# A change to a kernel

A Trainium2 kernel in raw Bass. Each change is traced through the code before it is run; then its result is given, and at the end why.

## The inputs

The reference program's inputs, by name, type and shape:

~~~text
x: float32 [32, 128, 32, 32]
L0_conv_gamma: float32 [128]
L0_conv_beta: float32 [128]
L0_conv_w_in: float32 [256, 128]
L0_conv_b_in: float32 [256]
L0_conv_w_ih: float32 [512, 256]
L0_conv_b_ih: float32 [512]
L0_conv_w_hh: float32 [512, 512]
L0_conv_b_hh: float32 [512]
L0_conv_w_out: float32 [128, 512]
L0_conv_b_out: float32 [128]
L0_ffn_router_w: float32 [128, 8]
L0_ffn_router_b: float32 [8]
L0_ffn_expert_w: float32 [8, 128, 128]
L0_ffn_expert_b: float32 [8, 128]
L1_conv_kernel: float32 [128, 9, 1, 128]
L1_conv_bias: float32 [128]
L1_ffn_W: float32 [128, 128]
L1_ffn_V: float32 [128, 128]
L1_ffn_gamma: float32 [128]
L1_ffn_beta: float32 [128]
~~~

## The kernel

This version passes the check below. Parts that the changes do not touch are left out, as marked.

~~~python
import concourse.bass as bass
from concourse import mybir
from contextlib import ExitStack
F32R = mybir.dt.float32r
F32 = mybir.dt.float32
BF16 = mybir.dt.bfloat16
U32 = mybir.dt.uint32
ALU = mybir.AluOpType
ACT = mybir.ActivationFunctionType
B, C, HH, WW = 32, 128, 32, 32
L = HH * WW
STEPS = 4
TOK = STEPS * B
GROUPS = L // STEPS
PER_ROW = WW // STEPS
IMGS = B // PER_ROW
RIN, RH = 256, 512
KI, KH = RIN // 128, RH // 128
NE = 8
TAPS, PAD = 9, 4
EPS_C, EPS_T, EPS_BN = 1e-6, 1e-5, 1e-5
LAG = dict(z=0, rnn=1, moe=2, put=3, conv=PER_ROW + 3, ln=PER_ROW + 4, wx=PER_ROW + 5)
def stages_in(slot):
    return frozenset(s for s, lag in LAG.items() if 0 <= slot - lag < GROUPS)
def segments():
    pairs = (GROUPS + max(LAG.values()) + 1) // 2
    kind = [(stages_in(2 * p), stages_in(2 * p + 1), stages_in(2 * p + 2)) for p in range(pairs)]
    out = []
    for p in range(pairs):
        if out and kind[p] == kind[out[-1][0]]:
            out[-1][1] += 1
        else:
            out.append([p, 1])
    return [tuple(x) for x in out]
def metaformer(nc, x, w_inT, b_in, w_ihT, b_ih, w_hhT, b_hh, w_outT, b_out, gamma0, beta0,
               router_w, router_b, expert_w, expert_b, conv_w, conv_b, ffn_w, ffn_vT, gamma1, beta1,
               lt_rows, out):
    ctx = ExitStack()
    with ctx:
        def sb(name, shape, dt=F32):
            return ctx.enter_context(nc.sbuf_tensor(name, shape, dt))
        def sem(name):
            return ctx.enter_context(nc.semaphore(name))
        X = sb("X", [128, B, L])
        XR = sb("XR", [128, 2, L])
        LROW = sb("LROW", [128, 2, WW, B])
        CI = sb("CI", [128, 2, B, WW])
        Y = sb("Y", [128, B, WW])
        WHH = sb("WHH", [128, KH, RH])
        WIH = sb("WIH", [128, KI, RH])
        WIN = sb("WIN", [128, RIN])
        WINS = sb("WINS", [128, RIN])
        WOUT = sb("WOUT", [128, KH, C])
        EWH, EWL = (sb(n, [128, NE * C], F32R) for n in ("EWH", "EWL"))
        RW = sb("RW", [128, NE])
        CW = sb("CW", [128, TAPS * C])
        FW = sb("FW", [128, C])
        FWT = sb("FWT", [128, C])
        VT = sb("VT", [128, C])
        EB = sb("EB", [NE, C])
        RB = sb("RB", [128, NE])
        BIN = sb("BIN", [128, KI])
        ZB = sb("ZB", [128, KI])
        BOUT = sb("BOUT", [128, 1])
        CB = sb("CB", [128, 1])
        G0, B0, G1, B1 = (sb(n, [128, 1]) for n in ("G0", "B0", "G1", "B1"))
        BX = sb("BX", [3 * KH, 128], BF16)
        SEL = sb("SEL", [3 * KH, KH * B], BF16)
        IDRW = sb("IDRW", [128, 128 + NE])
        IDN, RWC = IDRW[:, 0:128], IDRW[:, 128:128 + NE]
        STX = sb("STX", [128, 2, 4, 6])
        MVX = sb("MVX", [128, 4, 4, 2])
        VX, MX0, RX, NX = (sb(n, [128, 4, 4]) for n in ("VX", "MX0", "RX", "NX"))
        IOTA = sb("IOTA", [128, NE])
        NHALF = sb("NHALF", [128, 4])
        WXS = sb("WXS", [128, GROUPS // 2, 6])
# ... lines 77 to 81 left out
        XIN = sb("XIN", [128, 2, TOK])
        TH = sb("TH", [128, KI, TOK])
        INP = sb("INP", [128, 2, KI, TOK])
        HTOK = sb("HTOK", [128, 128])
        H = sb("H", [128, 2, KH, STEPS, B])
        TC = sb("TC", [128, TOK])
        TCH, TCL = (sb(n, [128, TOK], F32R) for n in ("TCH", "TCL"))
        ACC = sb("ACC", [128, C])
        ACC2 = sb("ACC2", [128, C])
        XLT = sb("XLT", [128, C])
        LTOK = sb("LTOK", [128, C])
        T3C = sb("T3C", [128, TOK])
        LC = sb("LC", [128, TOK])
        CC = sb("CC", [128, IMGS, WW + 2 * PAD])
        GP = sb("GP", [128, 128])
        GR = sb("GR", [128, NE])
        GA = sb("GA", [128, NE])
        GB = sb("GB", [128, NE])
        GT = sb("GT", [NE, TOK])
        LG = sb("LG", [128, NE])
        MX = sb("MX", [128, 8])
        IX = sb("IX", [128, 8], U32)
        IXF = sb("IXF", [128, 8])
        EX, DN, G_1, G_2 = (sb(n, [128, 1]) for n in ("EX", "DN", "G_1", "G_2"))
        ST1, ST2, ST3 = (sb(n, [128, 6]) for n in ("ST1", "ST2", "ST3"))
        MV1, MV2, MV3 = (sb(n, [128, 2]) for n in ("MV1", "MV2", "MV3"))
        V1, V2, V3, V0, V4 = (sb(n, [128, 1]) for n in ("V1", "V2", "V3", "V0", "V4"))
        R1, R2, R3 = (sb(n, [128, 1]) for n in ("R1", "R2", "R3"))
        bank = [ctx.enter_context(nc.psum_tensor(f"bank{i}", [128, 512], F32)) for i in range(8)]
        bPRE = bank[0:2]
        EPS_BANKS = [bank[2], bank[3]]
        bZ, bC, bT, bM = bank[4], bank[5], bank[6], bank[7]
        WXSF = WXS[:, :, :].rearrange("p t s -> p (t s)")
        BRA = WXSF[0:1, 0:RH]
        BRB = INP[0:1, :, :, :].rearrange("p a k n -> p (a k n)")
        BHI = WXSF[0:1, 512:768].bitcast(BF16)
        BMID = XIN[0:1, :, :].rearrange("p a n -> p (a n)").bitcast(BF16)
        CEN = HTOK
        BLO = TH[0:1, :, :].rearrange("p k n -> p (k n)").bitcast(BF16)
        STAT0 = H[:, 0, :, :, :].rearrange("p k s b -> p (k s b)")[:, 0:64 * 6].rearrange("p (t s) -> p t s", s=6)
        FWS, FWST = T3C, LC
        XS = CI[:, :, :, :].rearrange("p a b w -> p (a b w)").rearrange("p (u n) -> p u n", u=4)
        XT = LROW[:, :, :, :].rearrange("p a w b -> p (a w b)").rearrange("p (u n) -> p u n", u=4)
        EWRAW = Y[:, :, :].rearrange("p b w -> p (b w)")
        XF = X[:, :, :].rearrange("p b l -> p (b l)")
        YS = Y[:, :, :].rearrange("p b w -> p (b w)").rearrange("p (w b) -> p w b", w=WW)
        x_ld = [sem(f"x_ld{i}") for i in range(4)]
        w_ld = sem("w_ld")
        b3_ld = sem("b3_ld")
        consts = sem("consts")
        pool_own, dve_own = sem("pool_own"), sem("dve_own")
        (tin_ps, mvx_ready, rx_ready, xt_ready, tout_ps, x_ready, norm_done, ewc_ps, ewc_sb, mv0_ready, r0_ready, zb_ps, sh0_ready,
         zb_ready, ys_zero, fwt_ps, fwt_sb) = (sem(n) for n in (
             "tin_ps", "mvx_ready", "rx_ready", "xt_ready", "tout_ps", "x_ready", "norm_done", "ewc_ps", "ewc_sb", "mv0_ready", "r0_ready",
             "zb_ps", "sh0_ready", "zb_ready", "ys_zero", "fwt_ps", "fwt_sb"))
        b_split, b_rows = sem("b_split"), sem("b_rows")
        (xin_ready, z_ps, th_ready, inp_ready, pre_ready, tanh_done, ht_ps, h_sb, o_ps, tc_ready, t1_ps, moe_ps,
         mv1_ready, r1_ready, mx_ready, e_ready, g_ready, gt_ps, gt_sb, acc_ps, acc_sb, comb_done, mv2_ready,
         r2_ready, xlt_ready, t23_ps, xl_sb, cc_ready, conv_ps, y_ready, t3c_ready, t4_ps, mv3_ready, r3_ready,
         l_tok, t5_ps, lc_sb, wx_ps, wxs, lrow, spilled, xr_ld) = (sem(n) for n in (
             "xin_ready", "z_ps", "th_ready", "inp_ready", "pre_ready", "tanh_done", "ht_ps", "h_sb", "o_ps", "tc_ready", "t1_ps",
             "moe_ps", "mv1_ready", "r1_ready", "mx_ready", "e_ready", "g_ready", "gt_ps", "gt_sb",
             "acc_ps", "acc_sb", "comb_done", "mv2_ready", "r2_ready", "xlt_ready", "t23_ps", "xl_sb", "cc_ready",
             "conv_ps", "y_ready", "t3c_ready", "t4_ps", "mv3_ready", "r3_ready", "l_tok", "t5_ps", "lc_sb",
             "wx_ps", "wxs", "lrow", "spilled", "xr_ld"))
        (mv4_ready, r4_ready, fws_ready, fwst_ps, fwst_sb, lr_ld, wx2_ps, pre2, y2, added, stored) = (
            sem(n) for n in ("mv4_ready", "r4_ready", "fws_ready", "fwst_ps", "fwst_sb", "lr_ld", "wx2_ps", "pre2",
                             "y2", "added", "stored"))
        stx, mv_own = sem("stx"), sem("mv_own")
        tch_ready, tcl_ready = sem("tch_ready"), sem("tcl_ready")
        (pv1, pv2, pv3, x3_ready, comb, st1, st2, st3, lg, gate, gr_ready, px1, px2) = (sem(n) for n in (
            "pv1", "pv2", "pv3", "x3_ready", "comb", "st1", "st2", "st3", "lg", "gate", "gr_ready", "px1", "px2"))
        SEGS = segments()
        WARM = (512, 512, 384)
        ZERO = INP[:, 0, :, :].rearrange("p k n -> p (k n)").bitcast(BF16)
        weights = [(WHH[:, :, :], w_hhT), (WIH[:, :, :], w_ihT), (WIN[:, :], w_inT), (WOUT[:, :, :], w_outT),
                   (EWRAW, expert_w), (RW[:, :], router_w), (CW[:, :], conv_w), (FW[:, :], ffn_w), (VT[:, :], ffn_vT),
                   (EB[:, :], expert_b), (BIN[:, :], b_in), (BOUT[:, :], b_out), (CB[:, :], conv_b),
                   (G0[:, :], gamma0), (B0[:, :], beta0), (G1[:, :], gamma1), (B1[:, :], beta1),
                   (BRA, b_ih), (BRB, b_hh), (RB[:, :], router_b.partition_broadcast(128))]
        W_LD = 16 * len(weights)
        sp_waits, pool_waits, dve_waits = sem("sp_waits"), sem("pool_waits"), sem("dve_waits")
        def wait_first(eng, s, value, count):
            eng.wait_ge(s, value)
            eng.sem_inc(count, 1)
        block = ctx.enter_context(nc.Block())
        def run(body):
            def over(eng):
                for p0, n in SEGS:
                    def pair(p, base):
                        for s in (0, 1):
                            body(p * 2 + s, s, stages_in(base + s), stages_in(base + s + 1))
                    if n == 1:
                        pair(p0, 2 * p0)
                    else:
                        with eng.Fori(p0, p0 + n) as p:
                            pair(p, 2 * p0)
            return over
        CHUNKS = B * L // 512
        def skewed(eng, first, second, lag):
            for t in range(8):
                first(t, t % 4)
                if t >= lag:
                    second(t - lag, (t - lag) % 4)
            with eng.Fori(2, CHUNKS // 4) as k:
                for u in range(4):
                    first(k * 4 + u, u)
                    second(k * 4 + (u - lag), (u - lag) % 4)
            for t in range(CHUNKS - lag, CHUNKS):
                second(t, t % 4)
        @block.sync
        def _(sp):
            def x_chunk(k, u, first=False):
                if not first:
                    wait_first(sp, tin_ps, (k - 1) * 4 + u + 1, sp_waits)
                sp.dma_start(XS[:, u, :], x[bass.ds((k & 15) * 2 + u // 2, 1), :, 512 * (u % 2):512 * (u % 2) + 512
                                            ].rearrange("b c l -> (b c) l")).then_inc(x_ld[u], 16)
            for u in range(4):
                x_chunk(0, u, first=True)
            with sp.Fori(1, 16) as k:
                for u in range(4):
                    x_chunk(k, u)
            def some_row(r):
                return r & (HH - 1)
            def xr_load(r):
                wait_first(sp, xr_ld, 16 * r, sp_waits)
                sp.dma_start(xr_row(r), x_row(r)).then_inc(xr_ld, 16)
            def xr_row(r):
                return XR[:, bass.ds(r & 1, 1), :].rearrange("p a (b w) -> p (a b) w", b=B)
            def x_row(r):
                return x[:, :, bass.ds(some_row(r) * WW, WW)].rearrange("b c w -> c b w")
            def spill(r):
                wait_first(sp, lrow, PER_ROW * (r + 1), sp_waits)
                wait_first(sp, spilled, 16 * (r + 2), sp_waits)
                sp.dma_start(lt_rows[bass.ds(some_row(r), 1), :, :].rearrange("r c n -> (r c) n"),
                             LROW[:, bass.ds(r & 1, 1), :, :].rearrange("p a w b -> p (a w b)")).then_inc(spilled, 16)
            for r in range(4):
                if r >= 2:
                    wait_first(sp, tc_ready, PER_ROW * (r - 1), sp_waits)
                xr_load(r)
            with sp.Fori(0, HH - 4) as r:
                spill(r)
                wait_first(sp, tc_ready, PER_ROW * (r + 3), sp_waits)
                xr_load(r + 4)
            def lr_load(r):
                wait_first(sp, lr_ld, 16 * r, sp_waits)
                sp.dma_start(XR[:, bass.ds(r & 1, 1), :].rearrange("p a n -> p (a n)"),
                             lt_rows[bass.ds(some_row(r), 1), :, :].rearrange("r c n -> (r c) n")).then_inc(lr_ld, 16)
            for r in range(HH - 4, HH):
                spill(r)
                if r == HH - 4:
                    wait_first(sp, tc_ready, GROUPS, sp_waits)
                    lr_load(0)
                    lr_load(1)
            wait_first(sp, spilled, 16 * (HH + 2), sp_waits)
            def four_rows(q, loads):
                for u in range(loads):
                    wait_first(sp, wx2_ps, 16 * q + 4 * u + 4, sp_waits)
                    lr_load(q * 4 + u + 2)
                wait_first(sp, added, 8 * q + 8, sp_waits)
                sp.dma_start(out[:, :, bass.ds((q & 7) * 4 * WW, 4 * WW)].rearrange("b c l -> c b l"),
                             X[:, :, bass.ds((q & 7) * 4 * WW, 4 * WW)]).then_inc(stored, 16)
            with sp.Fori(0, HH // 4 - 1) as q:
                four_rows(q, 4)
            four_rows(HH // 4 - 1, 2)
            wait_first(sp, stored, 16 * (HH // 4), sp_waits)
        @block.gpsimd
        def _(pool):
            own = [0]
            def link(ins):
                own[0] += 1
                ins.then_inc(pool_own, 1)
                pool.wait_ge(pool_own, own[0])
# ... lines 255 to 257 left out
            pool.wait_ge(consts, 1)
            nc.gpsimd.tensor_scalar(CEN[:, :], IDN, -1.0 / C, None, ALU.add).then_inc(consts, 1)
            for e in range(NE):
                nc.gpsimd.memset(IOTA[:, e:e + 1], float(e)).then_inc(consts, 1)
# ... lines 262 to 267 left out
            nc.gpsimd.memset(GP[:, :], 0.0).then_inc(consts, 1)
            nc.gpsimd.memset(H[:, 1, :, :, :], 0.0).then_inc(consts, 1)
            link(nc.gpsimd.memset(NHALF[:, :], -0.5))
            def rstd(r, v, mv, eps, ready):
                link(nc.gpsimd.tensor_scalar(v[:, :], mv[:, 1:2], eps, None, ALU.add))
                nc.gpsimd.tensor_tensor(r[:, :], v[:, :], NHALF[:, 0:1], ALU.pow).then_inc(ready, 1)
            with pool.Fori(0, CHUNKS // 4) as k:
                for u in range(4):
                    t = k * 4 + u
                    pool.wait_ge(mvx_ready, t + 1)
                    nc.gpsimd.tensor_tensor(RX[:, u, :], VX[:, u, :], NHALF[:, :], ALU.pow).then_inc(px1, 1)
                    pool.wait_ge(px1, t + 1)
                    nc.gpsimd.tensor_tensor(NX[:, u, :], MX0[:, u, :], RX[:, u, :], ALU.mult).then_inc(rx_ready, 1)
            pool.wait_ge(ewc_sb, 3)
            nc.gpsimd.memset(Y[:, :, :], 0.0).then_inc(ys_zero, 1)
            nc.gpsimd.memset(V3[:, :], 0.0).then_inc(spilled, 16)
            nc.gpsimd.memset(V2[:, :], 0.0).then_inc(spilled, 16)
            pool.wait_ge(mv0_ready, 1)
            rstd(R0, V0, MV0, EPS_BN, r0_ready)
            def gather(i, s):
                nc.gpsimd.tensor_copy(XIN[:, s, :].rearrange("p (s b) -> p s b", s=STEPS),
                                      X[:, :, bass.ds((i & (GROUPS - 1)) * STEPS, STEPS)].rearrange("p b s -> p s b")
                                      ).then_inc(xin_ready, 1)
            pool.wait_ge(norm_done, 64)
            pool.wait_ge(b_rows, 16 * 3 * KH)
            gather(0, 0)
            pool.wait_ge(ys_zero, 1)
            def slot(i, s, on, nxt):
                q, l, n, o = i - LAG["conv"], i - LAG["ln"], i - LAG["put"], i - LAG["moe"]
                if "conv" in on:
                    if "put" in on:
                        pool.wait_ge(xl_sb, n)
                    else:
                        pool.wait_ge(xl_sb, GROUPS)
                    pool.wait_ge(conv_ps, q)
                    pool.wait_ge(y_ready, q)
                    b0 = (q & (PER_ROW - 1)) * IMGS
                    row = (q >> 3) & (HH - 1)
                    nc.gpsimd.tensor_tensor(
                        CC[:, :, PAD:PAD + WW],
                        CI[:, :, :, :].rearrange("p a b w -> p (a b) w")[:, bass.ds((row & 1) * B + b0, IMGS), :],
                        Y[:, bass.ds(b0, IMGS), :], ALU.add).then_inc(cc_ready, 1)
                if "z" in nxt:
                    wait_first(pool, z_ps, i, pool_waits)
                    gather(i + 1, 1 - s)
                if "moe" in on:
                    wait_first(pool, tc_ready, o + 1, pool_waits)
                    nc.gpsimd.tensor_copy(TCH[:, :], TC[:, :]).then_inc(tch_ready, 1)
                    pool.wait_ge(tch_ready, o + 1)
                    nc.gpsimd.tensor_tensor(TCL[:, :], TC[:, :], TCH[:, :], ALU.subtract).then_inc(tcl_ready, 1)
                if "ln" in on:
                    wait_first(pool, mv3_ready, l + 1, pool_waits)
                    nc.gpsimd.tensor_scalar(V3[:, :], MV3[:, 1:2], EPS_T, None, ALU.add).then_inc(pv3, 1)
                    pool.wait_ge(pv3, l + 1)
                    nc.gpsimd.tensor_tensor(R3[:, :], V3[:, :], NHALF[:, 0:1], ALU.pow).then_inc(r3_ready, 1)
                if "put" in on:
                    wait_first(pool, mv2_ready, n + 1, pool_waits)
                    nc.gpsimd.tensor_scalar(V2[:, :], MV2[:, 1:2], EPS_C, None, ALU.add).then_inc(pv2, 1)
                    pool.wait_ge(pv2, n + 1)
                    nc.gpsimd.tensor_tensor(R2[:, :], V2[:, :], NHALF[:, 0:1], ALU.pow).then_inc(r2_ready, 1)
                if "moe" in on:
                    wait_first(pool, mv1_ready, o + 1, pool_waits)
                    nc.gpsimd.tensor_scalar(V1[:, :], MV1[:, 1:2], EPS_T, None, ALU.add).then_inc(pv1, 1)
                    pool.wait_ge(pv1, o + 1)
                    nc.gpsimd.tensor_tensor(R1[:, :], V1[:, :], NHALF[:, 0:1], ALU.pow).then_inc(r1_ready, 1)
                if "conv" in on:
                    pool.wait_ge(y_ready, q + 1)
                    pool.wait_ge(t4_ps, q)
                    b0 = (q & (PER_ROW - 1)) * IMGS
                    row = (q >> 3) & (HH - 1)
                    here = X[:, bass.ds(b0, IMGS), bass.ds(row * WW, WW)]
                    t3 = T3C[:, :].rearrange("p (b w) -> p b w", b=IMGS)
                    nc.gpsimd.tensor_tensor(t3, here, Y[:, bass.ds(b0, IMGS), :], ALU.add).then_inc(t3c_ready, 1)
                    wait_first(pool, t3c_ready, q + 1, pool_waits)
                    nc.gpsimd.tensor_copy(here, t3).then_inc(x3_ready, 1)
                if "ln" in on:
                    pool.wait_ge(lc_sb, l + 1)
                    row = (l >> 3) & (HH - 1)
                    wait_first(pool, spilled, 16 * row + 16, pool_waits)
                    nc.gpsimd.tensor_copy(
                        LROW[:, :, :, :].rearrange("p a w b -> p (a w) b")[
                            :, bass.ds((row & 1) * WW, WW), bass.ds((l & (PER_ROW - 1)) * IMGS, IMGS)],
                        LC[:, :].rearrange("p (b w) -> p w b", b=IMGS)).then_inc(lrow, 1)
            run(slot)(pool)
            pool.wait_ge(x3_ready, GROUPS)
            nc.gpsimd.memset(INP[:, 0, :, :], 0.0)
            nc.gpsimd.memset(YS[:, WW - 1, :], 0.0).then_inc(y2, 1)
            pool.wait_ge(mv4_ready, 1)
            rstd(R4, V4, MV4, EPS_BN, r4_ready)
        @block.scalar
        def _(act):
            for dst, src in weights:
                act.dma_start(dst, src).then_inc(w_ld, 16)
            def normed(t, u):
                act.wait_ge(rx_ready, t + 1)
                for j in range(4):
                    last = nc.scalar.activation(XT[:, u, j * 128:(j + 1) * 128], bank[u][:, j * 128:(j + 1) * 128],
                                                ACT.Identity, scale=RX[:, u, j:j + 1], bias=NX[:, u, j:j + 1])
                last.then_inc(xt_ready, 1)
            def evict(t, u):
                act.wait_ge(tout_ps, t + 1)
                nc.scalar.copy(XF[:, bass.ds((t & (CHUNKS - 1)) * 512, 512)], bank[4 + u][:, :]).then_inc(x_ready, 1)
            skewed(act, normed, evict, 2)
            act.wait_ge(b_split, 1)
            for j in range(KH):
                for part, src in enumerate((BHI, BMID, BLO)):
                    act.dma_start(BX[3 * j + part:3 * j + part + 1, :], src[:, j * 128:(j + 1) * 128]).then_inc(b_rows, 16)
            def slot(i, s, on, nxt):
                g, o, n, q, l = i - 1, i - LAG["moe"], i - LAG["put"], i - LAG["conv"], i - LAG["ln"]
                def step(t):
                    if "rnn" in on:
                        act.wait_ge(pre_ready, STEPS * g + t + 1)
                        nc.scalar.activation(HTOK[:, :], bPRE[t % 2][:, 0:128], ACT.Tanh).then_inc(tanh_done, 1)
                    if t == 0 and "put" in on:
                        act.wait_ge(gt_ps, n + 1)
                        nc.scalar.copy(GT[:, :], bM[0:NE, 256:256 + TOK]).then_inc(gt_sb, 1)
                    if "rnn" in on:
                        act.wait_ge(ht_ps, STEPS * g + t + 1)
                        nc.scalar.copy(H[:, 1 - s, :, t, :], bPRE[t % 2][:, 128:256].rearrange("p (k b) -> p k b", k=KH)
                                       ).then_inc(h_sb, 1)
                step(0)
                if "put" in on:
                    act.wait_ge(acc_ps, n + 1)
                    act.wait_ge(t23_ps, n)
                    nc.scalar.copy(ACC[:, :], bT[:, 0:C]).then_inc(acc_sb, 1)
                if "z" in on:
                    act.wait_ge(z_ps, i + 1)
                    act.wait_ge(inp_ready, i)
                    for k in range(KI):
                        last = nc.scalar.activation(TH[:, k, :], bZ[:, k * TOK:(k + 1) * TOK], ACT.Tanh,
                                                    bias=ZB[:, k:k + 1])
                    last.then_inc(th_ready, 1)
                step(1)
                step(2)
                if "conv" in on:
                    act.wait_ge(conv_ps, q + 1)
                    nc.scalar.activation(Y[:, bass.ds((q & (PER_ROW - 1)) * IMGS, IMGS), :],
                                         bC[:, 0:TOK].rearrange("p (b w) -> p b w", b=IMGS), ACT.Relu,
                                         bias=CB[:, 0:1]).then_inc(y_ready, 1)
                if "moe" in on:
                    act.wait_ge(mx_ready, o + 1)
                    nc.scalar.activation(EX[:, :], MX[:, 0:1], ACT.Exp, scale=-1.0, bias=MX[:, 1:2]).then_inc(e_ready, 1)
                step(3)
                if "put" in on:
                    act.wait_ge(t23_ps, n + 1)
                    nc.scalar.copy(X[:, :, bass.ds((n & (GROUPS - 1)) * STEPS, STEPS)].rearrange("p b s -> p s b"),
                                   bC[:, 0:TOK].rearrange("p (s b) -> p s b", s=STEPS))
                    nc.scalar.copy(
                        CI[:, :, :, :].rearrange("p a b w -> p (a b) w")[
                            :, bass.ds(((n >> 3) & 1) * B, B), bass.ds((n & (PER_ROW - 1)) * STEPS, STEPS)
                        ].rearrange("p b s -> p s b"),
                        bC[:, TOK:2 * TOK].rearrange("p (s b) -> p s b", s=STEPS)).then_inc(xl_sb, 1)
                if "ln" in on:
                    act.wait_ge(t5_ps, l + 1)
                    if "wx" in on:
                        act.wait_ge(wx_ps, l)
                        act.wait_ge(lrow, l)
                    nc.scalar.copy(LC[:, :], bC[:, 2 * C:3 * C]).then_inc(lc_sb, 1)
            run(slot)(act)
            act.wait_ge(fwst_sb, 1)
            def row(r, first=False):
                for w in range(WW):
                    if w % 16 == 15 and not (first and w == 15):
                        act.wait_ge(added, 2 * r + w // 16)
                    act.wait_ge(pre2, WW * r + w + 1)
                    nc.scalar.activation(YS[:, w, :], bank[w // 16][:, (w % 16) * B:(w % 16 + 1) * B], ACT.Sigmoid,
                                         bias=SH1[:, 0:1]).then_inc(y2, 1)
            row(0, first=True)
            with act.Fori(1, HH) as r:
                row(r)
        @block.vector
        def _(dve):
            own = [0]
            def link(ins):
                own[0] += 1
                ins.then_inc(dve_own, 1)
                dve.wait_ge(dve_own, own[0])
# ... lines 445 to 451 left out
            def over_channels(t, u):
# ... lines 453 to 463 left out
                nc.vector.tensor_scalar(MX0[:, u, :], MVX[:, u, :, 0], -1.0, None, ALU.mult)
                nc.vector.tensor_scalar(VX[:, u, :], MVX[:, u, :, 1], EPS_C, None, ALU.add).then_inc(mvx_ready, 1)
            def over_tokens(t, u):
                at = t & (CHUNKS - 1)
                dve.wait_ge(x_ready, t + 1)
                nc.vector.bn_stats(STAT0[:, bass.ds(at, 1), :].rearrange("p t s -> p (t s)"),
                                   XF[:, bass.ds(at * 512, 512)]).then_inc(norm_done, 1)
            for t in range(4):
                over_channels(t, t)
# ... lines 473 to 497 left out
            def slot(i, s, on, nxt):
                o, n, l, w = i - LAG["moe"], i - LAG["put"], i - LAG["ln"], i - LAG["wx"]
                if "moe" in on:
                    dve.wait_ge(o_ps, o + 1)
                    dve.wait_ge(xr_ld, 16 * ((o >> 3) + 1))
                    dve.wait_ge(moe_ps, o)
                    src = XR[:, :, :].rearrange("p a (b w) -> p (a b) w", b=B)[
                        :, bass.ds(((o >> 3) & 1) * B, B), bass.ds((o & (PER_ROW - 1)) * STEPS, STEPS)]
                    nc.vector.scalar_tensor_tensor(
                        TC[:, :].rearrange("p (s b) -> p s b", s=STEPS), bM[:, 0:TOK].rearrange("p (s b) -> p s b", s=STEPS),
                        BOUT[:, 0:1], src.rearrange("p b s -> p s b"), ALU.add, ALU.add).then_inc(tc_ready, 1)
                if "z" in on:
                    dve.wait_ge(th_ready, i + 1)
# ... lines 511 to 515 left out
                def experts(es):
                    for e in es:
                        src = EPS_BANKS[e // 4][:, (e % 4) * C:(e % 4 + 1) * C]
                        acc = (ACC, ACC2)[e % 2]
                        if e >= 2:
                            dve.wait_ge(comb, NE * n + e - 1)
                        if e == 1:
                            ins = nc.vector.tensor_scalar(ACC2[:, :], src, GR[:, 1:2], None, ALU.mult)
                        else:
                            ins = nc.vector.scalar_tensor_tensor(acc[:, :], src, GR[:, e:e + 1], acc[:, :], ALU.mult, ALU.add)
                        ins.then_inc(comb, 1)
# ... lines 527 to 538 left out
                if "put" in on:
                    experts(range(4, NE))
                    dve.wait_ge(comb, NE * n + NE)
                    nc.vector.tensor_tensor(ACC[:, :], ACC[:, :], ACC2[:, :], ALU.add).then_inc(comb_done, 1)
                if "ln" in on:
                    dve.wait_ge(r3_ready, l + 1)
                    nc.vector.tensor_scalar(LTOK[:, :], bT[:, 256:256 + C], MV3[:, 0:1], R3[:, 0:1],
                                            ALU.subtract, ALU.mult).then_inc(l_tok, 1)
                if "put" in on:
                    dve.wait_ge(comb_done, n + 1)
                    nc.vector.bn_stats(ST2[:, :], ACC[:, :]).then_inc(st2, 1)
                    wait_first(dve, st2, n + 1, dve_waits)
                    nc.vector.bn_aggr(MV2[:, :], ST2[:, :]).then_inc(mv2_ready, 1)
# ... lines 552 to 560 left out
                if "moe" in on:
# ... lines 562 to 570 left out
                    nc.vector.tensor_copy(IXF[:, :], IX[:, :])
                    nc.vector.tensor_scalar(DN[:, :], EX[:, :], 1.0, None, ALU.add).then_inc(gate, 1)
                    dve.wait_ge(gate, 5 * o + 2)
                    nc.vector.reciprocal(G_1[:, :], DN[:, :]).then_inc(gate, 1)
# ... lines 575 to 583 left out
                    dve.wait_ge(g_ready, o + 1)
                    nc.vector.tensor_scalar(GR[:, :], GP[:, 0:NE], R1[:, 0:1], None, ALU.mult).then_inc(gr_ready, 1)
                    dve.wait_ge(gr_ready, o + 1)
                if "wx" in on and s != LAG["wx"] % 2:
                    dve.wait_ge(wx_ps, w + 1)
                    nc.vector.bn_stats(WXS[:, bass.ds((w >> 1) & (GROUPS // 2 - 1), 1), :].rearrange("p t s -> p (t s)"),
                                       bZ[:, 256:256 + 2 * TOK]).then_inc(wxs, 1)
            run(slot)(dve)
            dve.wait_ge(wxs, GROUPS // 2)
            nc.vector.bn_aggr(MV4[:, :], WXS[:, :, :].rearrange("p t s -> p (t s)")).then_inc(mv4_ready, 1)
            dve.wait_ge(r4_ready, 1)
            link(nc.vector.tensor_tensor(SC1[:, :], G1[:, :], R4[:, :], ALU.mult))
            nc.vector.tensor_scalar(FWS[:, :], FW[:, :], SC1[:, 0:1], None, ALU.mult).then_inc(fws_ready, 1)
            link(nc.vector.tensor_tensor(TMP1[:, :], MV4[:, 0:1], SC1[:, :], ALU.mult))
            link(nc.vector.tensor_tensor(SH1[:, :], B1[:, :], TMP1[:, :], ALU.subtract))
            dve.wait_ge(fwst_ps, 1)
            nc.vector.tensor_copy(FWST[:, :], bank[7][:, 0:C]).then_inc(fwst_sb, 1)
            with dve.Fori(0, HH) as r:
                for h in range(2):
                    dve.wait_ge(y2, WW * r + 16 * (h + 1) + 1)
                    here = X[:, :, bass.ds((r & (HH - 1)) * WW + 16 * h, 16)]
                    nc.vector.tensor_tensor(here, here, YS[:, 16 * h:16 * h + 16, :].rearrange("p w b -> p b w"),
                                            ALU.add).then_inc(added, 1)
        @block.tensor
        def _(pe):
            mm = nc.tensor.matmul
            pe.wait_ge(consts, 1)
            def tokens(t, u):
                pe.wait_ge(x_ld[u], 16 * (t // 4 + 1) if isinstance(t, int) else 4 * (t - u) + 16)
                if not isinstance(t, int) or t >= 4:
                    pe.wait_ge(xt_ready, t - 3)
                for j in range(4):
                    last = nc.tensor.transpose(bank[u][:, j * 128:(j + 1) * 128], XS[:, u, j * 128:(j + 1) * 128],
                                               IDN)
                last.then_inc(tin_ps, 1)
            def channels(t, u):
                pe.wait_ge(xt_ready, t + 1)
                if not isinstance(t, int) or t >= 4:
                    pe.wait_ge(x_ready, t - 3)
                for j in range(4):
                    last = nc.tensor.transpose(bank[4 + u][:, j * 128:(j + 1) * 128], XT[:, u, j * 128:(j + 1) * 128],
                                               IDN)
                last.then_inc(tout_ps, 1)
            skewed(pe, tokens, channels, 3)
            pe.wait_ge(norm_done, 64)
            pe.wait_ge(w_ld, W_LD)
            pe.wait_ge(consts, 2)
            for h in range(2):
                mm(bank[h][:, :], CEN[:, :], EWRAW[:, 512 * h:512 * h + 512], start=True, stop=True).then_inc(ewc_ps, 1)
            mm(bank[2][:, 0:NE], CEN[:, :], RW[:, :], start=True, stop=True).then_inc(ewc_ps, 1)
            nc.tensor.transpose(bank[3][:, 0:C], FW[:, :], IDN).then_inc(ewc_ps, 1)
            pe.wait_ge(ewc_sb, 4)
# ... lines 636 to 642 left out
            def slot(i, s, on, nxt):
                g, o, n = i - 1, i - LAG["moe"], i - LAG["put"]
                q, l, w = i - LAG["conv"], i - LAG["ln"], i - LAG["wx"]
                def inputs(t, par):
                    pre = bPRE[t % 2]
                    mm(pre[:, 0:128], SEL[:, :], BX[:, :], start=True, stop=False, skip_group_check=True)
                    for k in range(KI):
                        for j in range(KH):
                            mm(pre[B * j:B * j + B, 0:128], INP[:, par, k, t * B:(t + 1) * B],
                               WIH[:, k, j * 128:(j + 1) * 128], start=False, stop=False, skip_group_check=True)
                def step(t):
# ... lines 654 to 668 left out
                    if t == 0 and "put" in on:
                        pe.wait_ge(g_ready, n + 1)
                        nc.tensor.transpose(bM[:, 256:256 + TOK], GP[:, :], IDN).then_inc(gt_ps, 1)
                    if "rnn" in on:
                        pe.wait_ge(tanh_done, STEPS * g + t + 1)
                        nc.tensor.transpose(bPRE[t % 2][:, 128:256], HTOK[:, :], IDN).then_inc(ht_ps, 1)
                step(0)
                if "z" in on:
                    pe.wait_ge(xin_ready, i + 1)
                    if "wx" in on:
                        pe.wait_ge(wxs, w >> 1)
                    for k in range(KI):
                        last = mm(bZ[:, k * TOK:(k + 1) * TOK], WINS[:, k * 128:(k + 1) * 128], XIN[:, s, :],
                                  start=True, stop=True)
                    last.then_inc(z_ps, 1)
                if "put" in on:
                    pe.wait_ge(gt_sb, n + 1)
                    mm(bT[:, 0:C], GT[:, :], EB[:, :], start=False, stop=True, skip_group_check=True).then_inc(acc_ps, 1)
                if "moe" in on:
                    pe.wait_ge(h_sb, STEPS * (o + 1))
# ... lines 689 to 693 left out
                if "ln" in on:
                    if "put" in on:
                        pe.wait_ge(acc_sb, n + 1)
                    pe.wait_ge(t3c_ready, l + 1)
                    nc.tensor.transpose(bT[:, 256:256 + C], T3C[:, :], IDN).then_inc(t4_ps, 1)
                if "conv" in on:
                    pe.wait_ge(cc_ready, q + 1)
                    if "ln" in on:
                        pe.wait_ge(lc_sb, l)
                def expert_part(p):
                    h, k = p // 3, p % 3
                    tok, w4 = ((TCH, EWH), (TCH, EWL), (TCL, EWH))[k]
                    return mm(EPS_BANKS[h][:, :], tok[:, :], w4[:, 512 * h:512 * h + 512], start=(k == 0), stop=(k == 2))
                def taps(a, b):
                    for k in range(a, b):
                        last = mm(bC[:, 0:TOK].rearrange("p (b w) -> p b w", b=IMGS), CW[:, k * C:(k + 1) * C],
                                  CC[:, :, k:k + WW], start=(k == 0), stop=(k == TAPS - 1))
                    return last
# ... lines 712 to 716 left out
                if "moe" in on:
                    pe.wait_ge(tc_ready, o + 1)
                    if "ln" in on:
                        pe.wait_ge(l_tok, l + 1)
                    mm(bT[:, 0:C + NE], TC[:, :], IDRW[:, :], start=True, stop=True, skip_group_check=True
                       ).then_inc(t1_ps, 1)
# ... lines 723 to 730 left out
                if "wx" in on:
                    if "z" in on:
                        pe.wait_ge(inp_ready, i + 1)
                    else:
                        pe.wait_ge(wxs, w >> 1)
                    pe.wait_ge(lc_sb, w + 1)
                    half = TOK * ((s + LAG["wx"]) % 2)
                    mm(bZ[:, 256 + half:256 + half + TOK], FWT[:, :], LC[:, :], start=True, stop=True).then_inc(wx_ps, 1)
                if "ln" in on:
                    if "conv" in on:
                        pe.wait_ge(y_ready, q + 1)
                    pe.wait_ge(l_tok, l + 1)
                    nc.tensor.transpose(bC[:, 2 * C:3 * C], LTOK[:, :], IDN).then_inc(t5_ps, 1)
                if "put" in on:
                    pe.wait_ge(xlt_ready, n + 1)
                    if "conv" in on:
                        pe.wait_ge(y_ready, q + 1)
                    nc.tensor.transpose(bC[:, 0:C], ACC[:, :], IDN)
                    nc.tensor.transpose(bC[:, C:2 * C], XLT[:, :], IDN).then_inc(t23_ps, 1)
            run(slot)(pe)
            pe.wait_ge(fws_ready, 1)
            nc.tensor.transpose(bank[7][:, 0:C], FWS[:, :], IDN).then_inc(fwst_ps, 1)
            pe.wait_ge(fwst_sb, 1)
            def inputs(r, quarter):
                pe.wait_ge(lr_ld, 16 * (r + 1))
                at = 8 * B * (quarter % 2)
                src = XR[:, :, :].rearrange("p a (w b) -> p (a w) b", b=B)
                mm(bank[quarter // 2][:, at:at + 8 * B].rearrange("p (w b) -> p w b", b=B), FWST[:, :],
                   src[:, bass.ds((r & 1) * WW + 8 * quarter, 8), :],
                   start=(quarter % 2 == 0), stop=True, skip_group_check=True).then_inc(wx2_ps, 1)
            inputs(0, 0)
            inputs(0, 1)
            def zeros(cols):
                mm(bank[6][:, 0:cols], ZERO[:, 0:128], ZERO[:, 0:cols], start=True, stop=True)
            def row(r, last_row):
                for w in range(WW):
                    pe.wait_ge(y2, WW * r + w + 1)
                    mm(bank[w // 16][:, (w % 16) * B:(w % 16 + 1) * B], VT[:, :], YS[:, (w - 1) % WW, :],
                       start=False, stop=True, skip_group_check=True).then_inc(pre2, 1)
                    if w in (4, 8):
                        inputs(r, 2 + w // 8)
                    elif w in (20, 24) and not last_row:
                        inputs(r + 1, w // 8 - 2)
                    else:
                        for cols in WARM:
                            zeros(cols)
            with pe.Fori(0, HH - 1) as r:
                row(r, False)
            row(HH - 1, True)
def kernel(x, L0_conv_gamma, L0_conv_beta, L0_conv_w_in, L0_conv_b_in, L0_conv_w_ih, L0_conv_b_ih, L0_conv_w_hh,
           L0_conv_b_hh, L0_conv_w_out, L0_conv_b_out, L0_ffn_router_w, L0_ffn_router_b, L0_ffn_expert_w,
           L0_ffn_expert_b, L1_conv_kernel, L1_conv_bias, L1_ffn_W, L1_ffn_V, L1_ffn_gamma, L1_ffn_beta):
    import numpy as np
    import concourse.bacc as bacc
    from concourse.bass_utils import run_bass_kernel_spmd
    def parts(w):
        w = np.asarray(w)
        return w.reshape(-1, 128, w.shape[-1]).transpose(1, 0, 2)
    def col(v):
        return np.asarray(v).reshape(-1, 128).T
    def row(v):
        return np.asarray(v).reshape(1, -1)
    ins = dict(
# ... lines 794 to 806 left out
    for name, a in ins.items():
        a = np.ascontiguousarray(a)
        arrays[f"in_{name}"] = a
        args[name] = nc.dram_tensor(f"in_{name}", a.shape, mybir.dt.from_np(a.dtype), kind="ExternalInput").ap()
    lt_rows = nc.dram_tensor("lt_rows", (HH, C, L), F32).ap()
    out = nc.dram_tensor("out", (B, C, L), F32, kind="ExternalOutput").ap()
# ... lines 813 to 816 left out
~~~

## The check

Each version is built for the chip and then run in the instruction-level simulator with its race detector on. The run must end, and the outputs must be finite and agree with the reference within bounds. A version can fail by a data race, a semaphore race, a deadlock, NaN or inf, wrong values, a read of memory that it has not written, or a refusal by the build. The simulator fills memory that was never written with NaN and refuses most reads of bytes that still belong to an earlier tile.

## Change 1, to the kernel above

~~~diff
--- before.py
+++ after.py
@@ -43,7 +43,6 @@
             return ctx.enter_context(nc.semaphore(name))
         X = sb("X", [128, B, L])
         XR = sb("XR", [128, 2, L])
-        LROW = sb("LROW", [128, 2, WW, B])
         CI = sb("CI", [128, 2, B, WW])
         Y = sb("Y", [128, B, WW])
         WHH = sb("WHH", [128, KH, RH])
@@ -119,9 +118,9 @@
         CEN = HTOK
         BLO = TH[0:1, :, :].rearrange("p k n -> p (k n)").bitcast(BF16)
         STAT0 = H[:, 0, :, :, :].rearrange("p k s b -> p (k s b)")[:, 0:64 * 6].rearrange("p (t s) -> p t s", s=6)
-        FWS, FWST = T3C, LC
+        FWS, FWST = T3C, ACC
         XS = CI[:, :, :, :].rearrange("p a b w -> p (a b w)").rearrange("p (u n) -> p u n", u=4)
-        XT = LROW[:, :, :, :].rearrange("p a w b -> p (a w b)").rearrange("p (u n) -> p u n", u=4)
+        XT = XR[:, :, :].rearrange("p a n -> p (a n)").rearrange("p (u n) -> p u n", u=4)
         EWRAW = Y[:, :, :].rearrange("p b w -> p (b w)")
         XF = X[:, :, :].rearrange("p b l -> p (b l)")
         YS = Y[:, :, :].rearrange("p b w -> p (b w)").rearrange("p (w b) -> p w b", w=WW)
@@ -138,12 +137,12 @@
         (xin_ready, z_ps, th_ready, inp_ready, pre_ready, tanh_done, ht_ps, h_sb, o_ps, tc_ready, t1_ps, moe_ps,
          mv1_ready, r1_ready, mx_ready, e_ready, g_ready, gt_ps, gt_sb, acc_ps, acc_sb, comb_done, mv2_ready,
          r2_ready, xlt_ready, t23_ps, xl_sb, cc_ready, conv_ps, y_ready, t3c_ready, t4_ps, mv3_ready, r3_ready,
-         l_tok, t5_ps, lc_sb, wx_ps, wxs, lrow, spilled, xr_ld) = (sem(n) for n in (
+         l_tok, t5_ps, lc_sb, wx_ps, wxs, spilled, xr_ld) = (sem(n) for n in (
              "xin_ready", "z_ps", "th_ready", "inp_ready", "pre_ready", "tanh_done", "ht_ps", "h_sb", "o_ps", "tc_ready", "t1_ps",
              "moe_ps", "mv1_ready", "r1_ready", "mx_ready", "e_ready", "g_ready", "gt_ps", "gt_sb",
              "acc_ps", "acc_sb", "comb_done", "mv2_ready", "r2_ready", "xlt_ready", "t23_ps", "xl_sb", "cc_ready",
              "conv_ps", "y_ready", "t3c_ready", "t4_ps", "mv3_ready", "r3_ready", "l_tok", "t5_ps", "lc_sb",
-             "wx_ps", "wxs", "lrow", "spilled", "xr_ld"))
+             "wx_ps", "wxs", "spilled", "xr_ld"))
         (mv4_ready, r4_ready, fws_ready, fwst_ps, fwst_sb, lr_ld, wx2_ps, pre2, y2, added, stored) = (
             sem(n) for n in ("mv4_ready", "r4_ready", "fws_ready", "fwst_ps", "fwst_sb", "lr_ld", "wx2_ps", "pre2",
                              "y2", "added", "stored"))
@@ -210,30 +209,35 @@
                 return XR[:, bass.ds(r & 1, 1), :].rearrange("p a (b w) -> p (a b) w", b=B)
             def x_row(r):
                 return x[:, :, bass.ds(some_row(r) * WW, WW)].rearrange("b c w -> c b w")
-            def spill(r):
-                wait_first(sp, lrow, PER_ROW * (r + 1), sp_waits)
-                wait_first(sp, spilled, 16 * (r + 2), sp_waits)
-                sp.dma_start(lt_rows[bass.ds(some_row(r), 1), :, :].rearrange("r c n -> (r c) n"),
-                             LROW[:, bass.ds(r & 1, 1), :, :].rearrange("p a w b -> p (a w b)")).then_inc(spilled, 16)
-            for r in range(4):
-                if r >= 2:
-                    wait_first(sp, tc_ready, PER_ROW * (r - 1), sp_waits)
-                xr_load(r)
-            with sp.Fori(0, HH - 4) as r:
-                spill(r)
-                wait_first(sp, tc_ready, PER_ROW * (r + 3), sp_waits)
-                xr_load(r + 4)
+            def row(r, between=None):
+                for u in range(PER_ROW):
+                    wait_first(sp, lc_sb, PER_ROW * r + u + 1, sp_waits)
+                    sp.dma_start(lt_rows[bass.ds(some_row(r), 1), :, u * TOK:(u + 1) * TOK].rearrange("r c n -> (r c) n"),
+                                 LC[:, :]).then_inc(spilled, 16)
+                    if u == 6 and between:
+                        between()
             def lr_load(r):
                 wait_first(sp, lr_ld, 16 * r, sp_waits)
                 sp.dma_start(XR[:, bass.ds(r & 1, 1), :].rearrange("p a n -> p (a n)"),
                              lt_rows[bass.ds(some_row(r), 1), :, :].rearrange("r c n -> (r c) n")).then_inc(lr_ld, 16)
-            for r in range(HH - 4, HH):
-                spill(r)
-                if r == HH - 4:
-                    wait_first(sp, tc_ready, GROUPS, sp_waits)
-                    lr_load(0)
-                    lr_load(1)
-            wait_first(sp, spilled, 16 * (HH + 2), sp_waits)
+            def next_x(r):
+                wait_first(sp, tc_ready, PER_ROW * (r + 2), sp_waits)
+                xr_load(r + 3)
+            def first_lt():
+                wait_first(sp, tc_ready, GROUPS, sp_waits)
+                lr_load(0)
+                lr_load(1)
+            wait_first(sp, tout_ps, CHUNKS, sp_waits)
+            for r in range(3):
+                if r == 2:
+                    wait_first(sp, tc_ready, PER_ROW, sp_waits)
+                xr_load(r)
+            with sp.Fori(0, HH - 3) as r:
+                row(r, lambda: next_x(r))
+            row(HH - 3)
+            row(HH - 2, first_lt)
+            row(HH - 1)
+            wait_first(sp, spilled, 16 * GROUPS, sp_waits)
             def four_rows(q, loads):
                 for u in range(loads):
                     wait_first(sp, wx2_ps, 16 * q + 4 * u + 4, sp_waits)
@@ -280,8 +284,6 @@
                     nc.gpsimd.tensor_tensor(NX[:, u, :], MX0[:, u, :], RX[:, u, :], ALU.mult).then_inc(rx_ready, 1)
             pool.wait_ge(ewc_sb, 3)
             nc.gpsimd.memset(Y[:, :, :], 0.0).then_inc(ys_zero, 1)
-            nc.gpsimd.memset(V3[:, :], 0.0).then_inc(spilled, 16)
-            nc.gpsimd.memset(V2[:, :], 0.0).then_inc(spilled, 16)
             pool.wait_ge(mv0_ready, 1)
             rstd(R0, V0, MV0, EPS_BN, r0_ready)
             def gather(i, s):
@@ -340,14 +342,6 @@
                     nc.gpsimd.tensor_tensor(t3, here, Y[:, bass.ds(b0, IMGS), :], ALU.add).then_inc(t3c_ready, 1)
                     wait_first(pool, t3c_ready, q + 1, pool_waits)
                     nc.gpsimd.tensor_copy(here, t3).then_inc(x3_ready, 1)
-                if "ln" in on:
-                    pool.wait_ge(lc_sb, l + 1)
-                    row = (l >> 3) & (HH - 1)
-                    wait_first(pool, spilled, 16 * row + 16, pool_waits)
-                    nc.gpsimd.tensor_copy(
-                        LROW[:, :, :, :].rearrange("p a w b -> p (a w) b")[
-                            :, bass.ds((row & 1) * WW, WW), bass.ds((l & (PER_ROW - 1)) * IMGS, IMGS)],
-                        LC[:, :].rearrange("p (b w) -> p w b", b=IMGS)).then_inc(lrow, 1)
             run(slot)(pool)
             pool.wait_ge(x3_ready, GROUPS)
             nc.gpsimd.memset(INP[:, 0, :, :], 0.0)
@@ -421,7 +415,7 @@
                     act.wait_ge(t5_ps, l + 1)
                     if "wx" in on:
                         act.wait_ge(wx_ps, l)
-                        act.wait_ge(lrow, l)
+                        act.wait_ge(spilled, 16 * l)
                     nc.scalar.copy(LC[:, :], bC[:, 2 * C:3 * C]).then_inc(lc_sb, 1)
             run(slot)(act)
             act.wait_ge(fwst_sb, 1)
@@ -754,10 +748,10 @@
             def inputs(r, quarter):
                 pe.wait_ge(lr_ld, 16 * (r + 1))
                 at = 8 * B * (quarter % 2)
-                src = XR[:, :, :].rearrange("p a (w b) -> p (a w) b", b=B)
+                src = XR[:, bass.ds(r & 1, 1), :].rearrange("p a (b w) -> p (a b) w", b=B)[
+                    :, :, 8 * quarter:8 * quarter + 8].rearrange("p b w -> p w b")
                 mm(bank[quarter // 2][:, at:at + 8 * B].rearrange("p (w b) -> p w b", b=B), FWST[:, :],
-                   src[:, bass.ds((r & 1) * WW + 8 * quarter, 8), :],
-                   start=(quarter % 2 == 0), stop=True, skip_group_check=True).then_inc(wx2_ps, 1)
+                   src, start=(quarter % 2 == 0), stop=True, skip_group_check=True).then_inc(wx2_ps, 1)
             inputs(0, 0)
             inputs(0, 1)
             def zeros(cols):
~~~

### Trace

1. The diff in order.
   - The `LROW` buffer (2048 floats per partition) goes.
   - `FWST` becomes `ACC` instead of `LC`.
   - `XT` becomes a view of `XR` instead of `LROW`.
   - The `lrow` semaphore goes.
   - SP: `spill` is replaced by `row`, which sends `LC` to `lt_rows` in eight pieces per row. X loads now run three rows ahead through `next_x`, after a new wait on `tout_ps`. `first_lt` holds the first two `lr_load` calls.
   - Pool: two memsets that pre-incremented `spilled` go, and so does the `LC` to `LROW` copy with its waits on `lc_sb` and `spilled`.
   - ACT: the wait on `lrow` becomes `spilled` at `16 * l`.
   - PE: the phase-two `inputs` reads `XR` as (b w) instead of (w b).

2. Space and shapes. SBUF shrinks by 8 KiB per partition. `XT` needs 4 x 512 = 2048 floats and `XR` holds 2 x 1024 = 2048. `ACC` is [128, C] F32, the shape `LC` had. All three fit.

3. `XT` in `XR`: can an x load overwrite chunks that the PE still has to transpose? `channels` reads `XT[:, u, ...]` and its last transpose increments `tout_ps`, once per chunk, with CHUNKS = 32*1024/512 = 64. SP does `wait_first(sp, tout_ps, CHUNKS, sp_waits)` before `xr_load(0)`. Matmuls complete in program order by the Trainium skill's TensorE page, so 64 means every read is done. ACT's writes precede through `xt_ready`. Within the prologue, slot u is rewritten by `normed(t)` after `rx_ready`, and its four slots are shaped as before. The new wait closes this.

4. X loads. Rows 0 and 1 load at once; row 2 waits for `tc_ready` 8, that is, for all of row 0's reads. In `Fori(0, HH - 3)`, r runs 0 to 28 and loads rows 3 to 31.
   - r=0: `tc_ready` 16 frees row 1, and row 3 goes to slot 1.
   - r=14: `tc_ready` 128 frees row 15, and row 17 goes to slot 1.
   - r=28: `tc_ready` 240 frees row 29, and row 31 goes to slot 1.

   `xr_load` also waits `16 * r` on `xr_ld`, so one load is in flight at a time. Every row arrives, each in a free slot.

5. Can SP stall the pipeline inside `between`? It runs after piece u=6, hence after `lc_sb` 8r+7, which ACT gives in slot 8r+6+12 = 8r+18. The awaited `tc_ready` 8r+16 comes from o=8r+15 in slot 8r+17. That slot is earlier and needs only pieces already issued. Row r+3 is first needed at o=8r+24, slot 8r+26. For r=30, `first_lt` needs `tc_ready` 256 from slot 257, while piece 246 is signalled in slot 258. ACT at l=247 needs `spilled` 16*247, the DMA issued just before `between`. No cycle forms. The startup wait on `tc_ready` 8 ends in slot 9, before the first `lc_sb` in slot 12.

6. `LC` as a DMA source: can ACT overwrite it during the DMA? ACT writes `LC` for l after `wx_ps` l and `spilled` 16*l, but only under `if "wx" in on`. ln is on from slot 12 and wx from slot 13, so only l=0 skips the wait, and no earlier contents are then in use. For l=1 the wait is 16, for l=128 it is 2048, for l=255 it is 4080. Piece l is issued after `lc_sb` l+1, so piece l+1 cannot start before piece l has landed.

7. Is `spilled` ambiguous? The Trainium skill's DMA page warns that two DMAs in flight sharing a semaphore can fill each other's count. By step 6 only one is ever in flight, since each issue follows an ACT copy that waited for the full count of its predecessor. The removed Pool increments of 32 match the old offset `r + 2`, and the final wait is now `16 * GROUPS` = 4096 for 256 pieces. The counts agree. The DMA page gives no ceiling for a semaphore's value.

8. Layout through DRAM. Group l covers row l>>3 and images 4u to 4u+3; `LC` is ordered (b w), because `T3C` is filled as "(b w)" and transposed there and back. Piece u goes to columns u*128 to u*128+127, so element (b, w) lands at 32b+w. For u=7, b=31, w=31 that is 1023. `lr_load` copies this contiguously. `inputs` selects slot r&1, splits "(b w)", takes w from 8*quarter and permutes to [128, 8, 32], with steps 1 and 32. The output is (w b) with 256 columns, half a bank. The last quarter takes w=24..31. Partition stays dim 0, so the operand is legal; the PSUM page's contiguity warning concerns speed. Values agree.

9. DRAM order for `lr_load(0)` and `lr_load(1)`: SP does not wait on `spilled` itself here. It did wait for `lc_sb` 247, which follows ACT's wait on `spilled` 16*246, so rows 0 and 1 (pieces 0 to 15) have landed. `XR` is free by `tc_ready` 256. Later loads follow `spilled` 4096; slot reuse keeps `wx2_ps` 16q+4u+4, which is four quarters of row 4q+u.

10. `FWST` in `ACC`: the last reader is the PE transpose `bC[:, 0:C], ACC` at n=255. DVE writes `FWST` after `fwst_ps`, incremented by a later PE transpose, and `fws_ready` comes before that. The phase-two matmuls follow `fwst_sb`. The last piece's DMA still reads `LC`, and nothing writes `LC` any more.

11. Orders lost with Pool's removed block. Pool no longer waits on `lc_sb` l+1.
    - `R3`: could Pool rewrite it while DVE still reads it for `l_tok`? `mv3_ready` l+1 depends on the `T3C` transpose of l, and the PE waited for `l_tok` l at `t5_ps` in the previous slot. Closed; the statistics lines between are left out, but `T3C` reaches `bT` only through that transpose.
    - `TCH`: written after `tc_ready` o+1, whose DVE op waits `o_ps` and `moe_ps`. The old wait covered PE work up to `t5_ps` of the previous slot, which precedes `o_ps` on the PE anyway.
    - `T3C` and `CC` keep `t4_ps` q and `conv_ps` q.
    - The final `INP` memset follows `x3_ready` 256, behind `y_ready` and `conv_ps` of slot 266, long after the last recurrence reads.

    `V2` and `V3` lose a memset but are written before each read.

12. ACT no longer waits on Pool through `lrow`. Its `Y` write for q+8 waits `conv_ps` q+9, behind `cc_ready` q+9, which Pool issues after the explicit `t3c_ready` wait of earlier groups. `CI` reuse two rows later is covered by the same chain. `X` columns written by put belong to a different row than `here`. No lost order is needed.

13. Forecast. No fault appears in the printed lines. The riskiest new access is the asynchronous DMA read of the single `LC` buffer, closed by `act.wait_ge(spilled, 16 * l)`. Next is `XT` in `XR`, closed by the `tout_ps` wait. What remains open is only left-out code. The version should pass.

Verdict before the run: it passes the check (chance of passing: 88 in 100).

### Result

The version passed the check.

## Why change 1 passed

A near version failed with a data race:

~~~text
RaceCondition: Single-core race (core 0)
WRITE(LC) without proper synchronization with prior op READ(LC) that updates spilled to 4096, but this WRITE only waited on spilled >= 4080. The prior op is SDMA packets on HWDGE queue of SP (qSPDynamicHW) engines 0,1,2,3,4,5,6,7,8,9,10,11,12,13,14,15 (#353 on engine 0).
Prior Instruction I-311 :  SP DMACopy out=[dt.float32@lt_rows_set+4064128:[[1024, 128], [1, 128]]] in=[dt.float32@LC_set:[[128, 128], [1, 128]]] queue=qSPDynamicHW mode=Copy oob_is_err=True cce_op=AluOpType.bypass single_packet=False ant_dge_precooked=True  update:S[spilled]+=16
[cut]
~~~

From that version to this one:

~~~diff
--- before.py
+++ after.py
@@ -119,5 +119,5 @@
         BLO = TH[0:1, :, :].rearrange("p k n -> p (k n)").bitcast(BF16)
         STAT0 = H[:, 0, :, :, :].rearrange("p k s b -> p (k s b)")[:, 0:64 * 6].rearrange("p (t s) -> p t s", s=6)
-        FWS, FWST = T3C, LC
+        FWS, FWST = T3C, ACC
         XS = CI[:, :, :, :].rearrange("p a b w -> p (a b w)").rearrange("p (u n) -> p u n", u=4)
         XT = XR[:, :, :].rearrange("p a n -> p (a n)").rearrange("p (u n) -> p u n", u=4)
~~~

`LC` now feeds DMAs directly: SP sends each group with `sp.dma_start(lt_rows[...], LC[:, :]).then_inc(spilled, 16)`. Inside the loop ACT's `act.wait_ge(spilled, 16 * l)` guards each overwrite. At l=255 it asks for 4080, so pieces 0 to 254 have landed. Piece 255 raises `spilled` to 4096, and only SP waits for that, with `wait_first(sp, spilled, 16 * GROUPS, sp_waits)`. No printed wait carries 4096 to DVE before its phase-two copy into `FWST`.

The line that keeps this right is `FWS, FWST = T3C, ACC`. With `FWST` as `LC`, `nc.vector.tensor_copy(FWST[:, :], bank[7][:, 0:C])` would write under the last DMA. The near version's message says so: the read updates `spilled` to 4096, the write had waited for 4080, and offset 4064128 is 31*131072 + 7*128, row 31, piece 7. The writer is cut from the message; that copy is the only printed write that the one-line repair moves off `LC`. The rule comes from the message and agrees with the DMA page: only the full completion count shows that a DMA is done.

Before the change `FWST` was also `LC`, but the DMA source was `LROW`. Pool was `LC`'s copier, and DVE's `r4_ready` wait followed Pool's last copy in its queue. `ACC` is safe because its last PE transpose precedes the one that raises `fwst_ps`.

The trace in hindsight. The forecast was right. Step 10 decided it: "The last piece's DMA still reads `LC`, and nothing writes `LC` any more" is exactly what the near version breaks. Step 6 correctly bounds the loop at 4080 for l=255, the number in the message. Step 13 named the in-loop wait on `spilled` and the `XT` wait on `tout_ps` as the places to watch; the near run shows that the reuse after the loop also needed care. Step 11 rested partly on left-out statistics and expert lines; the pass settles that doubt and bears out the layout of step 8, for the simulator. Chip behaviour: not run.

To carry over. When a buffer becomes the source of a DMA, check every alias that is written after the loop, and whether that writer waits for the last DMA's full count rather than the count the loop's final trip needed.
